# A change to a kernel

A Trainium2 kernel in Tile. Each change is traced through the code before it is run; then its result is given, and at the end why.

## The reference

~~~python
import numpy as np
import jax
import jax.numpy as jnp
def _softmax(x, axis=-1):
    return jax.nn.softmax(x, axis=axis)
def _gelu(x):
    return jax.nn.gelu(x, approximate=True)
def _silu(x):
    return jax.nn.silu(x)
def _sigmoid(x):
    return jax.nn.sigmoid(x)
def _layernorm(x, axis=-1, eps=1e-5):
    m = jnp.mean(x, axis=axis, keepdims=True)
    v = jnp.var(x, axis=axis, keepdims=True)
    return (x - m) / jnp.sqrt(v + eps)
def _scatter_add(tgt, idx, src, axis=0):
    return tgt.at[idx].add(src)
def _segment_sum(src, seg, n):
    return jax.ops.segment_sum(src, seg, n)
kernel_name = 'mk_conv_seq_d2_conv_nchw512_da11cf'
def setup_inputs(seed: int = 0):
    np.random.seed(seed)
    _w = jnp.asarray
    def _rec_inputs():
        import jax
        import jax.numpy as jnp
        _gk = jax.random.key(seed)
        x = -0.0002928 + 1 * jax.random.normal(jax.random.fold_in(_gk, 1), (8, 512, 32, 32), jnp.float32)
        return x
    x = _rec_inputs()
    def _L0_conv_setup():
        import jax, jax.numpy as jnp
        import numpy as np
        import math
        C = 512
        NUM_HEADS = 8
        HEAD_DIM = C // NUM_HEADS
        GROUPS = 8
        EPS = 1e-05
        key = jax.random.key(seed)
        ks = jax.random.split(key, 7)
        B, H, W = (8, 32, 32)
        x = jax.random.normal(ks[0], (B, C, H, W), dtype=jnp.float32)
        gn_scale = jax.random.normal(ks[1], (C,), dtype=jnp.float32) * 0.02 + 1.0
        gn_bias = jax.random.normal(ks[2], (C,), dtype=jnp.float32) * 0.02
        qkv_w = jax.random.normal(ks[3], (3 * C, C), dtype=jnp.float32) / math.sqrt(C)
        qkv_b = jax.random.normal(ks[4], (3 * C,), dtype=jnp.float32) * 0.02
        proj_w = jax.random.normal(ks[5], (C, C), dtype=jnp.float32) / math.sqrt(C)
        proj_b = jax.random.normal(ks[6], (C,), dtype=jnp.float32) * 0.02
        return {'x': x, 'gn_scale': gn_scale, 'gn_bias': gn_bias, 'qkv_w': qkv_w, 'qkv_b': qkv_b, 'proj_w': proj_w, 'proj_b': proj_b}
    _L0_conv_all = _L0_conv_setup()
    _L0_conv_in = {k: v for k, v in _L0_conv_all.items() if k in ('gn_scale', 'gn_bias', 'qkv_w', 'qkv_b', 'proj_w', 'proj_b', )}
    del _L0_conv_all
    def _L1_conv_setup():
        import jax, jax.numpy as jnp
        import numpy as np
        NUM_HEADS = 8
        NUM_GROUPS = 32
        EPS = 1e-05
        key = jax.random.key(seed)
        ks = jax.random.split(key, 7)
        B, C, H, W = (8, 512, 32, 32)
        x = jax.random.normal(ks[0], (B, C, H, W), dtype=jnp.float32)
        gn_w = jnp.ones((C,), dtype=jnp.float32)
        gn_b = jnp.zeros((C,), dtype=jnp.float32)
        qkv_w = jax.random.normal(ks[1], (3 * C, C), dtype=jnp.float32) * (1.0 / np.sqrt(C))
        qkv_b = jnp.zeros((3 * C,), dtype=jnp.float32)
        proj_w = jax.random.normal(ks[2], (C, C), dtype=jnp.float32) * (1.0 / np.sqrt(C))
        proj_b = jnp.zeros((C,), dtype=jnp.float32)
        return {'x': x, 'gn_w': gn_w, 'gn_b': gn_b, 'qkv_w': qkv_w, 'qkv_b': qkv_b, 'proj_w': proj_w, 'proj_b': proj_b}
    _L1_conv_all = _L1_conv_setup()
    _L1_conv_in = {k: v for k, v in _L1_conv_all.items() if k in ('gn_w', 'gn_b', 'qkv_w', 'qkv_b', 'proj_w', 'proj_b', )}
    del _L1_conv_all
    return {
        "x": x,
        "L0_conv_gn_scale": _L0_conv_in["gn_scale"],
        "L0_conv_gn_bias": _L0_conv_in["gn_bias"],
        "L0_conv_qkv_w": _L0_conv_in["qkv_w"],
        "L0_conv_qkv_b": _L0_conv_in["qkv_b"],
        "L0_conv_proj_w": _L0_conv_in["proj_w"],
        "L0_conv_proj_b": _L0_conv_in["proj_b"],
        "L1_conv_gn_w": _L1_conv_in["gn_w"],
        "L1_conv_gn_b": _L1_conv_in["gn_b"],
        "L1_conv_qkv_w": _L1_conv_in["qkv_w"],
        "L1_conv_qkv_b": _L1_conv_in["qkv_b"],
        "L1_conv_proj_w": _L1_conv_in["proj_w"],
        "L1_conv_proj_b": _L1_conv_in["proj_b"],
    }
def reference(x, L0_conv_gn_scale, L0_conv_gn_bias, L0_conv_qkv_w, L0_conv_qkv_b, L0_conv_proj_w, L0_conv_proj_b, L1_conv_gn_w, L1_conv_gn_b, L1_conv_qkv_w, L1_conv_qkv_b, L1_conv_proj_w, L1_conv_proj_b):
    import jax
    import jax.numpy as jnp
    def _L0_conv_ref(x, gn_scale, gn_bias, qkv_w, qkv_b, proj_w, proj_b):
        import jax, jax.numpy as jnp
        import numpy as np
        import math
        C = 512
        NUM_HEADS = 8
        HEAD_DIM = C // NUM_HEADS
        GROUPS = 8
        EPS = 1e-05
        B, C_, H, W = x.shape
        N = H * W
        residual = x
        xg = x.reshape(B, GROUPS, C_ // GROUPS * H * W)
        mean = xg.mean(axis=-1, keepdims=True)
        var = xg.var(axis=-1, keepdims=True)
        xn = ((xg - mean) * jax.lax.rsqrt(var + EPS)).reshape(B, C_, H, W)
        xn = xn * gn_scale[None, :, None, None] + gn_bias[None, :, None, None]
        xt = xn.reshape(B, C_, N)
        qkv = jnp.einsum('oc,bcn->bon', qkv_w, xt) + qkv_b[None, :, None]
        q, k, v = jnp.split(qkv, 3, axis=1)
        q = q.reshape(B, NUM_HEADS, HEAD_DIM, N)
        k = k.reshape(B, NUM_HEADS, HEAD_DIM, N)
        v = v.reshape(B, NUM_HEADS, HEAD_DIM, N)
        scale = 1.0 / math.sqrt(HEAD_DIM)
        attn = jnp.einsum('bhdi,bhdj->bhij', q, k) * scale
        attn = jax.nn.softmax(attn, axis=-1)
        out = jnp.einsum('bhij,bhdj->bhdi', attn, v)
        out = out.reshape(B, C_, N)
        out = jnp.einsum('oc,bcn->bon', proj_w, out) + proj_b[None, :, None]
        return out.reshape(B, C_, H, W) + residual
    def _L1_conv_ref(x, gn_w, gn_b, qkv_w, qkv_b, proj_w, proj_b):
        import jax, jax.numpy as jnp
        import numpy as np
        NUM_HEADS = 8
        NUM_GROUPS = 32
        EPS = 1e-05
        B, C, H, W = x.shape
        G = NUM_GROUPS
        hd = C // NUM_HEADS
        scale = hd ** (-0.5)
        xg = x.reshape(B, G, C // G, H, W)
        mean = xg.mean(axis=(2, 3, 4), keepdims=True)
        var = xg.var(axis=(2, 3, 4), keepdims=True)
        xn = ((xg - mean) * jax.lax.rsqrt(var + EPS)).reshape(B, C, H, W)
        xn = xn * gn_w[None, :, None, None] + gn_b[None, :, None, None]
        qkv = jnp.einsum('bchw,oc->bohw', xn, qkv_w) + qkv_b[None, :, None, None]
        qkv = qkv.reshape(B, 3, NUM_HEADS, hd, H * W).transpose(1, 0, 2, 4, 3)
        q, k, v = (qkv[0], qkv[1], qkv[2])
        attn = jax.nn.softmax(jnp.einsum('bhqd,bhkd->bhqk', q, k) * scale, axis=-1)
        out = jnp.einsum('bhqk,bhkd->bhqd', attn, v)
        out = out.transpose(0, 1, 3, 2).reshape(B, C, H, W)
        out = jnp.einsum('bchw,oc->bohw', out, proj_w) + proj_b[None, :, None, None]
        return out + x
    def _gn(v, G=32, eps=1e-5):
        B_, C_, H_, W_ = v.shape
        g = v.reshape(B_, G, C_ // G, H_, W_)
        m = jnp.mean(g, axis=(2, 3, 4), keepdims=True)
        s = jnp.var(g, axis=(2, 3, 4), keepdims=True)
        return ((g - m) / jnp.sqrt(s + eps)).reshape(v.shape)
    def _ln_c(v, eps=1e-6):
        m = jnp.mean(v, axis=1, keepdims=True)
        s = jnp.var(v, axis=1, keepdims=True)
        return (v - m) / jnp.sqrt(s + eps)
    def _ln_t(v, eps=1e-5):
        m = jnp.mean(v, axis=-1, keepdims=True)
        s = jnp.var(v, axis=-1, keepdims=True)
        return (v - m) / jnp.sqrt(s + eps)
    def _to_tokens(v):
        B_, C_, H_, W_ = v.shape
        return v.reshape(B_, C_, H_ * W_).transpose(0, 2, 1)
    def _from_tokens(t, like):
        B_, C_, H_, W_ = like.shape
        return t.transpose(0, 2, 1).reshape(B_, C_, H_, W_)
    x = _L0_conv_ref(x, L0_conv_gn_scale, L0_conv_gn_bias, L0_conv_qkv_w, L0_conv_qkv_b, L0_conv_proj_w, L0_conv_proj_b)
    x = _L1_conv_ref(x, L1_conv_gn_w, L1_conv_gn_b, L1_conv_qkv_w, L1_conv_qkv_b, L1_conv_proj_w, L1_conv_proj_b)
    return x
~~~

## The kernel

This version passes the check below. Parts that the changes do not touch are left out, as marked.

~~~python
import math
from collections import deque
from contextlib import ExitStack
from functools import partial
import concourse.bass as bass
import concourse.tile as tile
from concourse import mybir
from concourse.bass import ts
from concourse.masks import make_identity
F32 = mybir.dt.float32
I32 = mybir.dt.int32
AF = mybir.ActivationFunctionType
ALU = mybir.AluOpType
AX = mybir.AxisListType
DEP = mybir.DependencyInfo(mybir.DependencyClass.Sync, mybir.DependencyReason.DATA)
P = 128
HEADS = 8
EPS = 1e-5
GROUPS = (8, 32)
GAMMA, BETA, QB, KB, VB, PB = range(6)
SUM_MIN, SUM_MAX = 2.0**-20, 2.0**60
def name_of(i):
    return getattr(i, "ins", i).name
def fast_path(ctx, tc, x, qkv_wT, proj_wT, vecs, groups, out, flag):
    nc = tc.nc
    B, C, N = x.shape
    CC = C // P
    D = C // HEADS
    NT = N // P
    FD = 512
    NH = N // FD
    H = P // 2
    FD2 = FD // 2
    BL = 32
    SCALE = 1.0 / math.sqrt(D)
    INNER = (2, 3, 4)
    assert D == H and C == FD
    def pool(name, bufs, **kw):
        return ctx.enter_context(tc.tile_pool(name=name, bufs=bufs, **kw))
# ... lines 40 to 45 left out
    ppool = pool("ppool", 4)
    accpool = pool("accpool", 2)
    tpool = pool("tpool", 1)
    tmppool = pool("tmppool", 2)
    trpool = pool("trpool", 2)
    rbpool = pool("rbpool", 1)
    small = pool("small", 2)
    ps = pool("ps", 1, space=bass.MemoryType.PSUM)
    dram = pool("dram", 2, space=bass.MemoryType.DRAM)
    mids = pool("mids", 1, space=bass.MemoryType.DRAM)
    sbank = [ps.tile([P, 2, FD], F32, tag=f"s{i}", name=f"s{i}") for i in range(2)]
    apair = [ps.tile([P, 2, FD], F32, tag=f"a{i}", name=f"a{i}") for i in range(2)]
    abank = [apair[i // 2][:, i % 2, :] for i in range(4)]
    turns = [t[:, i, :] for i in range(2) for t in (*sbank, *apair)]
    vec = const.tile([P, 2, 6, CC], F32, name="vec")
    gmat = const.tile([P, 2, P], F32, name="gmat")
    ones = const.tile([P, H], F32, name="ones")
    half = const.tile([P, CC], F32, name="half")
    okay = const.tile([P, 2 * BL], F32, name="okay")
    asum = const.tile([P, 2 * B * CC], F32, name="asum")
    inner_left = [
        mids.tile([P, 2, len(INNER), 3, P], F32, tag=f"il{l}", name=f"il{l}") for l in range(2)
    ]
    mid = [mids.tile([C, N], F32, tag=f"mid{b}", name=f"mid{b}") for b in range(B)]
    units = [(l, b) for l in range(2) for b in range(B)]
    def gate(*insts):
        n = nc.tensor.nop(nofuse=True)
        n = getattr(n, "ins", n)
        for i in insts:
            tc.add_manual_dep(n, name_of(i), DEP, reason="tiles of the PE run independently")
    def load_x(u, tiles):
        l, b = units[u]
        src = x[b] if l == 0 else mid[b]
        for c in range(CC):
            nc.sync.dma_start(tiles[c], src[c * P : (c + 1) * P, :])
    def load_xn(u):
        t = xnpool.tile([P, CC, N], F32, tag="xn", name=f"xn_{u}")
        load_x(u, [t[:, c, :] for c in range(CC)])
        return t
    def load_res(u):
        tiles = [ppool.tile([P, N], F32, tag="p", name=f"x_{u}_{c}") for c in range(CC)]
        load_x(u, tiles)
        return tiles
    def load_weights(l):
        mats = []
        src = qkv_wT[l].rearrange("(c p) o -> p c o", p=P)
        for i in range(3):
            a = wpool.tile([P, CC, C], F32, tag=f"w{i}", name=f"w{i}_{l}")
            nc.sync.dma_start(a, src[:, :, i * C : (i + 1) * C])
            mats.append(a)
        return mats
    def mix_weights(l, mats, engine, first=0):
        lefts, parts = [], []
        add, sub = engine.tensor_add, engine.tensor_sub
        for i, a in enumerate(mats, first):
            a11, a12 = a[:, :2, :FD2], a[:, 2:, :FD2]
            a21, a22 = a[:, :2, FD2:], a[:, 2:, FD2:]
            s1, s2, s4 = (
                wpool.tile([P, 2, FD2], F32, tag=f"s{k}w{i}", name=f"s{k}w{i}_{l}")
                for k in (1, 2, 4)
            )
            parts += [
                partial(add, s1, a21, a22), partial(sub, s2, s1, a11),
                partial(sub, a21, a11, a21), partial(sub, s4, a12, s2),
            ]
            lefts.append({1: a11, 2: a12, 3: s4, 4: a22, 5: s1, 6: s2, 7: a21})
        return lefts, parts
    def mix_right(name, low, high):
        b11, b12 = low[:, :, :FD], low[:, :, FD:]
        b21, b22 = high[:, :, :FD], high[:, :, FD:]
        t1, t2, t4 = (
            tpool.tile([P, 2, FD], F32, tag=f"{name[0]}{k}", name=f"{name}_t{k}")
            for k in (1, 2, 4)
        )
        sub = nc.vector.tensor_sub
        parts = (
            partial(sub, t1, b12, b11), partial(sub, t2, b22, t1),
            partial(sub, t4, b21, t2), partial(sub, b12, b22, b12),
        )
        return {1: b11, 2: b21, 3: b22, 4: t4, 5: t1, 6: t2, 7: b12}, parts
    def mix_inner(u, right):
        gp = nc.gpsimd
        factors, parts = {}, []
        for k in INNER:
            b = right[k]
            b11, b12 = b[:, 0, :FD2], b[:, 0, FD2:]
            b21, b22 = b[:, 1, :FD2], b[:, 1, FD2:]
            t = ppool.tile([P, 4, FD2], F32, tag="p", name=f"r{k}_{u}")
            t1, t2, t3, t4 = (t[:, i, :] for i in range(4))
            parts += [
                partial(gp.tensor_sub, t1, b12, b11), partial(gp.tensor_sub, t2, b22, t1),
                partial(gp.tensor_sub, t3, b22, b12), partial(gp.tensor_sub, t4, b21, t2),
            ]
            factors[k] = {1: b11, 2: b21, 3: b22, 4: t4, 5: t1, 6: t2, 7: t3}
        return factors, parts
    def inner_lefts(k, left, made):
        a11, a12 = left[:, 0, :P], left[:, 1, :P]
        a21, a22 = left[:, 0, P:], left[:, 1, P:]
        s1, s2, s4 = (made[:, i, :] for i in range(3))
        return {1: a11, 2: a12, 3: s4, 4: a22, 5: s1, 6: s2, 7: a21}
    def mix_inner_left(l, lefts):
        add, sub = nc.gpsimd.tensor_add, nc.gpsimd.tensor_sub
        def part(n, k):
            t = tpool.tile([P, 2, FD], F32, tag=("o1", "o2", "o4")[n], name=f"l{k}_{l}")
            t = t.rearrange("p a b -> p (a b)")[:, : 6 * P].rearrange("p (i s o) -> p i s o", i=2, s=3)
            for i in range(2):
                left = lefts[i][k]
                a11, a12 = left[:, 0, :P], left[:, 1, :P]
                a21, a22 = left[:, 0, P:], left[:, 1, P:]
                s1, s2, s4 = (t[:, i, j, :] for j in range(3))
                add(s1, a21, a22)
                sub(s2, s1, a11)
                sub(a21, a11, a21)
                sub(s4, a12, s2)
                nc.sync.dma_start(inner_left[l][:, i, n], t[:, i])
        return [partial(part, n, k) for n, k in enumerate(INNER)]
    def load_inner_left(u):
        l, _ = units[u]
        flat = vpool.tile([P, NT, C], F32, tag="v", name=f"il_{u}").rearrange("p t o -> p (t o)")
        n = len(INNER) * 3 * P
        made = []
        for i in range(2):
            part = flat[:, i * n : (i + 1) * n].rearrange("p (k s o) -> p k s o", s=3, o=P)
            nc.sync.dma_start(part, inner_left[l][:, i])
            made.append({k: part[:, j] for j, k in enumerate(INNER)})
        return made, flat[:, NT * C - 2 * FD :].rearrange("p (a b) -> p a b", a=2)
    def load_proj(l, tag):
        w = wpool.tile([P, CC, C], F32, tag=tag, name=f"wproj_{l}_{tag}")
        nc.sync.dma_start(w, proj_wT[l].rearrange("(c p) o -> p c o", p=P))
        return w
    def norm_parts(u, xs):
        l, _ = units[u]
        st = {}
        def work(name):
            return small.tile([P, CC], F32, tag=name, name=f"{name}_{u}")
        def stats(c, h):
            if c == 0 and h == 0:
                st["stats"] = small.tile([P, CC, NH, 6], F32, tag="stats", name=f"stats_{u}")
                st["mv"] = small.tile([P, CC, 2], F32, tag="mv", name=f"mv_{u}")
            nc.vector.bn_stats(st["stats"][:, c, h, :], xs[:, c, ts(h, FD)])
        def aggregate():
            for c in range(CC):
                st["last"] = nc.vector.bn_aggr(
                    st["mv"][:, c, :], st["stats"][:, c, :, :].rearrange("p h s -> p (h s)")
                )
        def grouped(bank, rhs, *after):
            gate(*after)
            for r in range(2):
                rows = slice(r * H, (r + 1) * H)
                nc.tensor.matmul(
                    bank[rows, :CC], gmat[rows, l, rows], rhs[rows], start=True, stop=True
                )
        def means(bank, *after):
            grouped(bank, st["mv"][:, :, 0], st["last"], *after)
            mean = st["mean"] = work("mean")
            nc.vector.tensor_copy(mean, bank[:, :CC])
            d = work("d")
            nc.vector.tensor_sub(d, st["mv"][:, :, 0], mean)
            d2 = work("d2")
            nc.vector.tensor_mul(d2, d, d)
            e = st["e"] = work("e")
            st["last"] = nc.vector.tensor_add(e, d2, st["mv"][:, :, 1])
        def variances(bank, *after):
            grouped(bank, st["e"], st["last"], *after)
            var = st["var"] = work("var")
            st["last"] = nc.vector.tensor_scalar_add(var, bank[:, :CC], EPS)
            y = st["y"] = work("y")
            nc.gpsimd.tensor_tensor(y, var, half, ALU.pow)
# ... lines 214 to 229 left out
        def apply(c, h):
            cols = xs[:, c, ts(h, FD)]
            nc.scalar.activation(
                cols, cols, AF.Identity,
                bias=st["shift"][:, c : c + 1], scale=st["scale"][:, c : c + 1],
            )
        def apply_now(c):
            nc.vector.tensor_scalar(
                xs[:, c, :], xs[:, c, :], st["scale"][:, c : c + 1], st["shift"][:, c : c + 1],
                ALU.mult, ALU.add,
            )
        return st, stats, aggregate, means, variances, scales, apply, apply_now
    def norm_now(u, xs, between):
        _, stats, aggregate, means, variances, scales, apply, apply_now = norm_parts(u, xs)
# ... lines 244 to 249 left out
        for part in between:
# ... lines 251 to 259 left out
    def blocks(name, left, right, tokens, c11, others, done, u3, inner=None, rests=None):
        bx, by, bz = apair[0], sbank[0], apair[1]
        sums = []
        def products(bank, k, start, stop):
            a, b = left[k], right[k]
            for i in range(4 if tokens else 2):
                if tokens:
                    dst = bank[:, i // 2, (i % 2) * FD2 : (i % 2 + 1) * FD2]
                else:
                    dst = bank[:, i, :]
                for c in range(2):
                    at, moving = (b, a) if tokens else (a, b)
                    nc.tensor.matmul(
                        dst, at[:, c, ts(i, P)], moving[:, c, :],
                        start=start and c == 0 and not (tokens and i % 2),
                        stop=stop and c == 1, skip_group_check=True,
                    )
        def last_products(bank, k, one, two):
            if inner is None:
                products(bank, k, False, True)
                return None
            left, right = inner[k]
            one, two = one[:, 0, :FD2], two[:, 0, :FD2]
            tag = ("o1", "o2", "o4")[INNER.index(k)]
            rest = tpool.tile([P, 2, FD], F32, tag=tag, name=f"m{k}_{name}")
            def product(j, dst, start, stop):
                nc.tensor.matmul(
                    dst, left[j], right[j], start=start, stop=stop, skip_group_check=True
                )
            product(1, one, True, False)
# ... lines 290 to 294 left out
            product(5, two, True, True)
            nc.scalar.copy(rest[:, 1, FD2:], two)
            product(4, bank[:, 1, :FD2], False, True)
            product(7, one, False, True)
            nc.scalar.copy(rest[:, 1, :FD2], one)
            return rest
        def add_rest(r, h, rest):
            if rest is not None:
                add = nc.gpsimd.tensor_add
                add(rest[:, 0, FD2:], rest[:, 0, FD2:], rest[:, 1, FD2:])
                add(rest[:, 1, FD2:], rest[:, 1, :FD2], rest[:, 1, FD2:])
                rests(r, h, rest)
        def work(pool, tag, k):
            sums.append(pool.tile([P, 2, FD], F32, tag=tag, name=f"{k}_{name}"))
            return sums[-1]
# ... lines 310 to 317 left out
        rest = last_products(bx, 2, sbank[1], bz)
# ... lines 319 to 331 left out
        rest = last_products(by, 4, bx, sbank[1])
# ... lines 333 to 335 left out
        rest = last_products(bz, 3, sbank[1], bx)
        others(0, 1, bz, u2)
        add_rest(0, 1, rest)
        done(sums)
    def projections(w, rest):
        u = w.u
        l, _ = units[u]
        w.last = {"q": [], "k": [], "v": []}
        g = 0
        def done(_):
            nonlocal g
            g += 1
            for part in rest.get(g, ()):
                part()
        for sel, bias in (("q", QB), ("k", KB)):
            tiles = [
                qkpool.tile([P, N], F32, tag=sel, name=f"{sel}_{u}_{pr}") for pr in range(CC)
            ]
            def c11(bank):
                for i in range(2):
                    w.last[sel].append(
                        nc.scalar.activation(
                            tiles[i][:, :FD], bank[:, i, :], AF.Identity,
                            bias=vec[:, l, bias, i : i + 1],
                        )
                    )
            def others(r, h, bank, more):
                for i in range(2):
                    pr = 2 * r + i
                    w.last[sel].append(
                        nc.vector.scalar_tensor_tensor(
                            tiles[pr][:, ts(h, FD)], bank[:, i, :], vec[:, l, bias, pr : pr + 1],
                            more[:, i, :], ALU.add, ALU.add,
                        )
                    )
            def rests(r, h, rest):
                for i in range(2):
                    cols = tiles[2 * r + i][:, ts(h, FD)]
                    w.last[sel].append(nc.gpsimd.tensor_add(cols, cols, rest[:, i, :]))
            i = "qk".index(sel)
            left, inner, u3 = w.lefts[i], None, (ppool, "p")
            if w.inner:
                made, u3 = w.made
                inner = {
                    k: (inner_lefts(k, left[k], made[i][k]), w.inner[k]) for k in INNER
                }
            blocks(f"{sel}_{u}", left, w.right, False, c11, others, done, u3, inner, rests)
            setattr(w, sel, tiles)
        w.v = vpool.tile([P, NT, C], F32, tag="v", name=f"v_{u}")
        def of_tokens(t):
            return t.rearrange("p a (b o) -> p (a b) o", b=2)
        def v11(bank):
            w.last["v"].append(nc.scalar.copy(w.v[:, : NT // 2, :FD2], of_tokens(bank)))
        def v_others(r, h, bank, more):
            w.last["v"].append(
                nc.vector.tensor_add(
                    w.v[:, ts(h, NT // 2), ts(r, FD2)], of_tokens(bank), of_tokens(more)
                )
            )
        blocks(f"v_{u}", w.lefts[2], w.right, True, v11, v_others, done, (ppool, "p"))
    def project(w, after):
        l, b = units[w.u]
        dst = mid[b] if l == 0 else out[b]
        g = 0
        def plus(to, o, cols, more):
            return nc.vector.scalar_tensor_tensor(
                to, cols, vec[:, l, PB, o : o + 1], more, ALU.add, ALU.add
            )
        def done(sums):
            nonlocal g
            g += 1
            for i in range(2):
                if g == 2:
                    u2 = sums[1][:, i, :]
                    plus(u2, i, w.res[i][:, FD:], u2)
                elif g == 4:
                    u3 = sums[2][:, i, :]
                    plus(u3, 2 + i, w.res[2 + i][:, FD:], u3)
                elif g == 5:
                    p1 = sums[0][:, i, :]
                    plus(p1, 2 + i, w.res[2 + i][:, :FD], p1)
            after(g)
        def store(o, h):
            nc.sync.dma_start(dst[o * P : (o + 1) * P, ts(h, FD)], w.res[o][:, ts(h, FD)])
        def c11(bank):
            for i in range(2):
                cols = w.res[i][:, :FD]
                plus(cols, i, bank[:, i, :], cols)
                store(i, 0)
        def others(r, h, bank, more):
            for i in range(2):
                o = 2 * r + i
                w.evac[h] = nc.vector.tensor_add(
                    w.res[o][:, ts(h, FD)], bank[:, i, :], more[:, i, :]
                )
                store(o, h)
        w.evac = [None, None]
        blocks(f"o_{w.u}", w.left, w.right_o, False, c11, others, done, (rbpool, "rb"))
    def project_last(w, rest):
        l, b = units[w.u]
        dst = mid[b] if l == 0 else out[b]
        def products(g, c):
            o, h = divmod(g, NH)
            nc.tensor.matmul(
                turns[g], w.wproj[:, c, ts(o, P)], w.ao[c // 2][:, c % 2, ts(h, FD)],
                start=(c == 0), stop=(c == CC - 1),
            )
        for g in range(CC * NH):
            for c in range(CC - 1):
                products(g, c)
        for part in rest:
            part()
        for g in range(CC * NH):
            o, h = divmod(g, NH)
            products(g, CC - 1)
            cols = w.res[o][:, ts(h, FD)]
            nc.vector.scalar_tensor_tensor(
                cols, turns[g], vec[:, l, PB, o : o + 1], cols, ALU.add, ALU.add
            )
            nc.sync.dma_start(dst[o * P : (o + 1) * P, ts(h, FD)], cols)
    def attention(w, at_step, at_end):
        u = w.u
        w.ao = [
            aopool.tile([P, 2, N], F32, tag=f"ao{i}", name=f"ao_{u}_{i}") for i in range(2)
        ]
        n_chunks = CC * NH
        n_steps = n_chunks * NT
        state = {"exp": [], "p": [], "free": [[], []], "acc": {}}
        def scores(s):
            c, t = divmod(s, NT)
            pr, qh = divmod(c, NH)
            if s < 6:
                bank = (*sbank, apair[1])[s % 3]
                before = state["exp"][s - 3 : s - 2] if s >= 3 else []
            elif s == n_steps - 1:
                bank = apair[0]
                before = state["free"][0]
            else:
                bank = sbank[s % 2]
                before = [state["exp"][s - (3 if s < 8 else 2)]]
            if s == 0:
                before = before + w.last["q"] + w.last["k"] + (w.evac_before[:1] or w.last["v"])
            elif s == 2:
                before = before + w.evac_before
            gate(*before)
            for j in range(2):
                for e in range(2):
                    nc.tensor.matmul(
                        bank[e * H : (e + 1) * H, j, :],
                        w.k[pr][j * H : (j + 1) * H, t * P + e * H : t * P + (e + 1) * H],
                        w.q[pr][j * H : (j + 1) * H, ts(qh, FD)],
                        start=True,
                        stop=True,
                    )
            p = ppool.tile([P, 2, FD], F32, tag="p", name=f"p_{u}_{s}")
            exp = nc.scalar.activation(p, bank, AF.Exp, scale=SCALE)
            state["exp"].append(exp)
            state["p"].append(p)
            return p
        def products(s):
            p = state["p"][s]
            c, t = divmod(s, NT)
            pr, qh = divmod(c, NH)
            banks = abank[2 * (c % 2) : 2 * (c % 2) + 2]
            before = [state["exp"][s]]
            if t == 0:
                before += state["free"][c % 2]
            if s == 0:
                before += w.last["v"] + w.evac_before
            gate(*before)
            for r in range(2):
                rows = slice(r * H, (r + 1) * H)
                for j in range(2):
                    lo = pr * P + j * D
                    nc.tensor.matmul(
                        banks[r][j * H : (j + 1) * H, :],
                        w.v[rows, t, lo : lo + D],
                        p[rows, j, :],
                        start=(t == 0),
                        stop=(t == NT - 1),
                    )
        def summed(s, p):
            c, t = divmod(s, NT)
            if t == 0:
                state["first"] = p
                return
            acc = state["acc"].get(c)
            if t == 1:
                acc = accpool.tile([P, 2, FD], F32, tag="acc", name=f"acc_{u}_{c}")
                state["acc"][c] = acc
                nc.vector.tensor_add(acc, state["first"], p)
            else:
                nc.vector.tensor_add(acc, acc, p)
        def evacuate(c):
            pr, qh = divmod(c, NH)
            banks = abank[2 * (c % 2) : 2 * (c % 2) + 2]
            tmp = tmppool.tile([P, FD], F32, tag="tmp", name=f"tmp_{u}_{c}")
            i0 = nc.scalar.copy(tmp, banks[0])
            i1 = nc.vector.tensor_add(w.ao[pr // 2][:, pr % 2, ts(qh, FD)], banks[1], tmp)
            state["free"][c % 2] = [i0, i1]
        def transposed(c):
            tr = trpool.tile([P, 2, FD], F32, tag="tr", name=f"tr_{u}_{c}")
            nc.vector.transpose(tr, state["acc"].pop(c))
            state["tr"] = tr
        def reduced(c):
            pr, qh = divmod(c, NH)
            if qh == 0:
                state["red"] = small.tile([P, 2, NH, FD // BL], F32, tag="red", name=f"red_{u}_{pr}")
# ... lines 544 to 547 left out
            if qh == NH - 1:
                lt = small.tile([BL, P // BL - 1, 2 * BL], F32, tag="lt", name=f"lt_{u}_{pr}")
# ... lines 550 to 554 left out
        def reciprocals(pr):
            def work(name):
                return small.tile([BL, 2 * BL], F32, tag=name, name=f"{name}_{u}_{pr}", bufs=1)
            lt = state["lt"]
            one, two, tot, rows, rec = map(work, ("one", "two", "tot", "rows", "rec"))
            nc.vector.tensor_add(
                one, state["red"][:BL].rearrange("i j h f -> i (j h f)"), lt[:, 0, :]
            )
            nc.vector.tensor_add(two, lt[:, 1, :], lt[:, 2, :])
            nc.vector.tensor_add(tot, one, two)
            nc.vector.transpose(rows, tot)
            nc.vector.reciprocal(rec, rows)
            ok = okay[:BL]
            nc.vector.scalar_tensor_tensor(ok, tot, SUM_MAX, ok, ALU.is_le, ALU.mult)
            nc.vector.scalar_tensor_tensor(ok, tot, SUM_MIN, ok, ALU.is_ge, ALU.mult)
            drec = dram.tile([2, N], F32, tag="drec", name=f"drec_{u}_{pr}")
            nc.sync.dma_start(
                drec.rearrange("j (p i) -> p j i", i=BL), rec.rearrange("p (j i) -> p j i", i=BL)
            )
            rb = rbpool.tile([P, N], F32, tag="rb", name=f"rb_{u}_{pr}")
            for j in range(2):
                nc.sync.dma_start(
                    rb[j * H : (j + 1) * H, :], drec[j : j + 1, :].to_broadcast([H, N])
                )
            state["rb"] = rb
        def divide(pr):
            col = u * CC + pr
            nc.vector.scalar_tensor_tensor(
                w.ao[pr // 2][:, pr % 2, :], w.ao[pr // 2][:, pr % 2, :], 1.0, state["rb"], ALU.mult, ALU.mult,
                accum_out=asum[:, col : col + 1],
            )
        def add_bias(pr, h):
            cols = w.ao[pr // 2][:, pr % 2, ts(h, FD)]
            nc.scalar.activation(
                cols, cols, AF.Identity, bias=vec[:, units[u][0], VB, pr : pr + 1]
            )
# ... lines 591 to 619 left out
        reduced(n_chunks - 1)
        def divide_last():
            divide(CC - 1)
            for h in range(NH):
                add_bias(CC - 1, h)
        mixing = []
        def mix(*which):
            if not mixing:
                w.right_o, parts = mix_right(f"o_{u}", *w.ao)
                mixing.extend(parts)
            for i in which:
                mixing[i]()
        return {
            4: [lambda: reciprocals(CC - 1)], 10: [divide_last],
            17: [partial(mix, 0, 1)], 19: [partial(mix, 2)], 20: [partial(mix, 3)],
        }
    xn = load_xn(0)
    nc.sync.dma_start(vec, vecs.rearrange("p (l v c) -> p l v c", l=2, v=6))
    nc.sync.dma_start(gmat, groups.rearrange("l p m -> p l m"))
    lefts, mixing_w = mix_weights(0, load_weights(0), nc.vector)
    (left_o,), mixing_o = mix_weights(0, [load_proj(0, "wproj")], nc.vector, 3)
# ... lines 641 to 644 left out
    right, mixing = mix_right("x_0", xn[:, :2], xn[:, 2:])
    for part in mixing[:2]:
        part()
    rest = {g: mixing_w[2 * i + 2 : 2 * i + 4] for i, g in enumerate((1, 3, 5, 8, 10))}
    rest[12] = mixing_o
    old = None
    for u in range(2 * B):
        w = Unit()
        w.u, w.right, w.lefts, w.inner = u, right, lefts, None
        w.evac_before = []
        rest.setdefault(2, []).extend([mixing[3], mixing[2]])
        if u > 0:
            w.made = old.made_next
            w.inner, parts = mix_inner(u, right)
            for part in parts[:-4]:
                part()
            rest[2].extend(parts[-4:])
        if u == B + 1:
            rest[16] = mixing_o
        projections(w, rest)
        if old is not None:
            old.res = load_res(old.u)
        nxt = None
        if u + 1 < 2 * B:
# ... lines 669 to 675 left out
        if u == B - 1:
            lefts, mixing_w = mix_weights(1, load_weights(1), nc.gpsimd)
            for part in mixing_w:
                part()
        left_parts = mix_inner_left(units[u + 1][0], lefts) if u in (0, B - 1) else ()
        def stats_of(*which):
            for i in which if nxt is not None else ():
                nxt[1](i // NH, i % NH)
        if old is not None:
            old.left = left_o
            stats_after = {3: (0, 1, 2), 4: (3,), 6: (4, 5), 7: (6, 7)}
            project(old, lambda g: stats_of(*stats_after.get(g, ())))
            w.evac_before = old.evac
            if old.u == B - 1:
                (left_o,), mixing_o = mix_weights(1, [load_proj(1, "wproj")], nc.vector, 3)
        late = 1 if u == 0 else 0
        def at_step(s, state):
            if nxt is None:
# ... lines 694 to 717 left out
        def at_end():
            if u + 1 < 2 * B:
                w.made_next = load_inner_left(u + 1)
        rest = attention(w, at_step, at_end)
        old = w
    both = const.tile([P, 1], F32, name="both")
    def verdict():
        fin = small.tile([P, 2 * B * CC], F32, tag="fin", name="fin", bufs=1)
        nc.vector.tensor_scalar(fin, asum, 0.0, 0.0, ALU.mult, ALU.is_equal)
        low = small.tile([P, 2], F32, tag="low", name="low", bufs=1)
        nc.vector.tensor_reduce(low[:, 0:1], fin, AX.X, ALU.min)
        nc.vector.tensor_reduce(low[:, 1:2], okay, AX.X, ALU.min)
        nc.vector.tensor_mul(both, low[:, 0:1], low[:, 1:2])
    project_last(old, [part for g in (4, 10) for part in rest[g]] + [verdict])
    nc.tensor.matmul(turns[0][:1, :1], both, ones[:, :1], start=True, stop=True)
    nc.scalar.copy(flag, turns[0][:1, :1])
def general_path(ctx, tc, x, qkv_wT, proj_wT, vecs, groups, out):
    nc = tc.nc
    B, C, N = x.shape
    CC = C // P
    D = C // HEADS
    NT = N // P
    FD = 512
    NH = N // FD
    QC = 256
    KT = FD // P
    SCALE = 1.0 / math.sqrt(D)
    def pool(name, bufs, **kw):
        return ctx.enter_context(tc.tile_pool(name="g" + name, bufs=bufs, **kw))
# ... lines 747 to 757 left out
    def bank(name):
        return ps_1.tile([P, FD], F32, tag="bank", name="g" + name)
    vec = const.tile([P, 2, 6, CC], F32, name="gvec")
    nc.sync.dma_start(vec, vecs.rearrange("p (l v c) -> p l v c", l=2, v=6))
    gmat = const.tile([P, 2, P], F32, name="ggmat")
    nc.sync.dma_start(gmat, groups.rearrange("l p m -> p l m"))
    wqkv, wproj = [], []
    for l in range(2):
        w = const.tile([P, CC, 3 * C], F32, name=f"gwqkv_{l}")
        nc.sync.dma_start(w, qkv_wT[l].rearrange("(c p) o -> p c o", p=P))
        wqkv.append(w)
        w = const.tile([P, CC, C], F32, name=f"gwproj_{l}")
        nc.sync.dma_start(w, proj_wT[l].rearrange("(c p) o -> p c o", p=P))
        wproj.append(w)
    ident = const.tile([P, P], F32, name="gident")
    make_identity(nc, ident)
    def group_norm(l, xs):
        def work(name, *shape):
            return small.tile([P, *(shape or (CC,))], F32, tag=name, name=f"g{name}_{l}")
# ... lines 777 to 800 left out
        s1 = work("s1")
        nc.vector.tensor_mul(s1, var, r0)
        s2 = work("s2")
# ... lines 804 to 815 left out
        for c in range(CC):
            t = xnpool.tile([P, N], F32, tag="xn", name=f"gxn_{l}_{c}")
# ... lines 818 to 822 left out
    def layer(l, b, xs):
        xn = group_norm(l, xs)
        vT = []
        for t in range(NT):
# ... lines 827 to 832 left out
            v = vpool.tile([P, C], F32, tag="v", name=f"gv_{l}_{t}")
# ... lines 834 to 836 left out
        for pr in range(CC):
            q = qkpool.tile([P, N], F32, tag="q", name=f"gq_{l}_{pr}")
            k = qkpool.tile([P, N], F32, tag="k", name=f"gk_{l}_{pr}")
            ao = aopool.tile([P, N], F32, tag="ao", name=f"gao_{l}_{pr}")
# ... lines 841 to 859 left out
            for chunk in range(N // QC):
                pav = bank(f"pav_{l}_{pr}_{chunk}")
                for j in range(2):
                    rows = slice(j * D, (j + 1) * D)
                    pts = ptpool.tile([P, NT, QC], F32, tag="pts", name=f"gpts_{l}_{pr}_{chunk}_{j}")
                    for col in range(QC // P):
                        i = chunk * (QC // P) + col
                        name = f"{l}_{pr}_{i}_{j}"
                        s = ps_s.tile([P, N], F32, tag="s", name=f"gs_{name}")
# ... lines 869 to 873 left out
                        nmax = small.tile([P, 1], F32, tag="nmax", name=f"gnmax_{name}")
                        nc.vector.tensor_reduce(nmax, s, AX.X, ALU.max, negate=True)
                        p = ppool.tile([P, N], F32, tag="p", name=f"gp_{name}")
                        sums = small.tile([P, 1], F32, tag="sums", name=f"gsums_{name}")
                        nc.scalar.activation(p, s, AF.Exp, bias=nmax, accum_out=sums)
                        rsum = small.tile([P, 1], F32, tag="rsum", name=f"grsum_{name}")
# ... lines 880 to 910 left out
    with tc.For_i(0, B, 1) as b:
        xs = []
        for c in range(CC):
            t = xpool.tile([P, N], F32, tag="x", name=f"gx_{c}")
# ... lines 915 to 922 left out
def attention_blocks_kernel(tc, x, qkv_wT, proj_wT, vecs, groups, out):
    nc = tc.nc
    with tc.tile_pool(name="flag", bufs=1) as keep:
        flag = keep.tile([1, 1], I32, name="flag")
        with ExitStack() as ctx:
            ctx.enter_context(tc.manual_schedule())
            fast_path(ctx, tc, x, qkv_wT, proj_wT, vecs, groups, out, flag)
        good = nc.values_load(flag[0:1, 0:1], min_val=0, max_val=P)
        with tc.If(good < P, preferred_fallthrough_block=False):
            with ExitStack() as ctx:
                general_path(ctx, tc, x, qkv_wT, proj_wT, vecs, groups, out)
def kernel(**inputs):
# ... lines 935 to 938 left out
    B, C, H, W = given["x"].shape
# ... lines 940 to 962 left out
    aps = {
        name: nc.dram_tensor(name, a.shape, mybir.dt.from_np(a.dtype), kind="ExternalInput").ap()
        for name, a in arrays.items()
    }
    out = nc.dram_tensor("out_dram", (B, C, H * W), F32, kind="ExternalOutput").ap()
# ... lines 968 to 980 left out
~~~

## The check

Each version is built for the chip and then run in the instruction-level simulator with its race detector on. The run must end, and the outputs must be finite and agree with the reference within bounds. A version can fail by a data race, a semaphore race, a deadlock, NaN or inf, wrong values, a read of memory that it has not written, or a refusal by the build. The simulator fills memory that was never written with NaN and refuses most reads of bytes that still belong to an earlier tile. Tile gives a tile its slot at its first write; tiles of one tag take their slots in the order in which the code first writes them, while other ready work may be reordered; a deadlock over slots is found when the kernel is built.

## Change 1, to the kernel above

~~~diff
--- before.py
+++ after.py
@@ -46,7 +46,7 @@
     ppool = pool("ppool", 4)
     accpool = pool("accpool", 2)
     tpool = pool("tpool", 1)
-    tmppool = pool("tmppool", 2)
+    tmppool = pool("tmppool", 1)
     trpool = pool("trpool", 2)
     rbpool = pool("rbpool", 1)
     small = pool("small", 2)
@@ -63,9 +63,10 @@
     half = const.tile([P, CC], F32, name="half")
     okay = const.tile([P, 2 * BL], F32, name="okay")
     asum = const.tile([P, 2 * B * CC], F32, name="asum")
-    inner_left = [
-        mids.tile([P, 2, len(INNER), 3, P], F32, tag=f"il{l}", name=f"il{l}") for l in range(2)
-    ]
+    inner_left, inner_left_o = (
+        [mids.tile([P, n, len(INNER), 3, P], F32, tag=f"il{l}{n}", name=f"il{l}{n}") for l in range(2)]
+        for n in (2, 1)
+    )
     mid = [mids.tile([C, N], F32, tag=f"mid{b}", name=f"mid{b}") for b in range(B)]
     units = [(l, b) for l in range(2) for b in range(B)]
     def gate(*insts):
@@ -113,16 +114,16 @@
     def mix_right(name, low, high):
         b11, b12 = low[:, :, :FD], low[:, :, FD:]
         b21, b22 = high[:, :, :FD], high[:, :, FD:]
-        t1, t2, t4 = (
-            tpool.tile([P, 2, FD], F32, tag=f"{name[0]}{k}", name=f"{name}_t{k}")
-            for k in (1, 2, 4)
-        )
-        sub = nc.vector.tensor_sub
-        parts = (
-            partial(sub, t1, b12, b11), partial(sub, t2, b22, t1),
-            partial(sub, t4, b21, t2), partial(sub, b12, b22, b12),
-        )
-        return {1: b11, 2: b21, 3: b22, 4: t4, 5: t1, 6: t2, 7: b12}, parts
+        factors = {1: b11, 2: b21, 3: b22, 7: b12}
+        def part(i):
+            if i == 0:
+                for k, n in ((5, 1), (6, 2), (4, 4)):
+                    factors[k] = tpool.tile([P, 2, FD], F32, tag=f"{name[0]}{n}", name=f"{name}_t{n}")
+            t1, t2, t4 = (factors[k] for k in (5, 6, 4))
+            nc.vector.tensor_sub(
+                *((t1, b12, b11), (t2, b22, t1), (t4, b21, t2), (b12, b22, b12))[i]
+            )
+        return factors, [partial(part, i) for i in range(4)]
     def mix_inner(u, right):
         gp = nc.gpsimd
         factors, parts = {}, []
@@ -141,15 +142,28 @@
     def inner_lefts(k, left, made):
         a11, a12 = left[:, 0, :P], left[:, 1, :P]
         a21, a22 = left[:, 0, P:], left[:, 1, P:]
-        s1, s2, s4 = (made[:, i, :] for i in range(3))
+        s1, s2, s4 = made
         return {1: a11, 2: a12, 3: s4, 4: a22, 5: s1, 6: s2, 7: a21}
-    def mix_inner_left(l, lefts):
+    def mix_inner_o(u, right, k):
+        sub = nc.gpsimd.tensor_sub
+        b = right[k]
+        b11, b12 = b[:, 0, :FD2], b[:, 0, FD2:]
+        b21, b22 = b[:, 1, :FD2], b[:, 1, FD2:]
+        tag = {2: "x2", 3: "x1", 4: "x4"}[k]
+        t = tpool.tile([P, 4, FD2], F32, tag=tag, name=f"ro{k}_{u}")
+        t1, t2, t4 = (t[:, i, :] for i in range(3))
+        sub(t1, b12, b11)
+        sub(t2, b22, t1)
+        sub(b12, b22, b12)
+        sub(t4, b21, t2)
+        return {1: b11, 2: b21, 3: b22, 4: t4, 5: t1, 6: t2, 7: b12}, t[:, 3, :]
+    def mix_inner_left(l, lefts, dst):
         add, sub = nc.gpsimd.tensor_add, nc.gpsimd.tensor_sub
         def part(n, k):
             t = tpool.tile([P, 2, FD], F32, tag=("o1", "o2", "o4")[n], name=f"l{k}_{l}")
             t = t.rearrange("p a b -> p (a b)")[:, : 6 * P].rearrange("p (i s o) -> p i s o", i=2, s=3)
-            for i in range(2):
-                left = lefts[i][k]
+            for i, left in enumerate(lefts):
+                left = left[k]
                 a11, a12 = left[:, 0, :P], left[:, 1, :P]
                 a21, a22 = left[:, 0, P:], left[:, 1, P:]
                 s1, s2, s4 = (t[:, i, j, :] for j in range(3))
@@ -157,7 +171,7 @@
                 sub(s2, s1, a11)
                 sub(a21, a11, a21)
                 sub(s4, a12, s2)
-                nc.sync.dma_start(inner_left[l][:, i, n], t[:, i])
+                nc.sync.dma_start(dst[l][:, i, n], t[:, i])
         return [partial(part, n, k) for n, k in enumerate(INNER)]
     def load_inner_left(u):
         l, _ = units[u]
@@ -167,7 +181,7 @@
         for i in range(2):
             part = flat[:, i * n : (i + 1) * n].rearrange("p (k s o) -> p k s o", s=3, o=P)
             nc.sync.dma_start(part, inner_left[l][:, i])
-            made.append({k: part[:, j] for j, k in enumerate(INNER)})
+            made.append({k: [part[:, j, i, :] for i in range(3)] for j, k in enumerate(INNER)})
         return made, flat[:, NT * C - 2 * FD :].rearrange("p (a b) -> p a b", a=2)
     def load_proj(l, tag):
         w = wpool.tile([P, CC, C], F32, tag=tag, name=f"wproj_{l}_{tag}")
@@ -257,9 +271,10 @@
                 apply(c, h)
     class Unit:
         pass
-    def blocks(name, left, right, tokens, c11, others, done, u3, inner=None, rests=None):
+    def blocks(name, left, right, tokens, c11, others, done, u3, inner=None, rests=None,
+               rests_in=None):
         bx, by, bz = apair[0], sbank[0], apair[1]
-        sums = []
+        sums, taken = [], []
         def products(bank, k, start, stop):
             a, b = left[k], right[k]
             for i in range(4 if tokens else 2):
@@ -280,8 +295,8 @@
                 return None
             left, right = inner[k]
             one, two = one[:, 0, :FD2], two[:, 0, :FD2]
-            tag = ("o1", "o2", "o4")[INNER.index(k)]
-            rest = tpool.tile([P, 2, FD], F32, tag=tag, name=f"m{k}_{name}")
+            at, tag = rests_in[k]
+            rest = at.tile([P, 2, FD], F32, tag=tag, name=f"m{k}_{name}")
             def product(j, dst, start, stop):
                 nc.tensor.matmul(
                     dst, left[j], right[j], start=start, stop=stop, skip_group_check=True
@@ -296,7 +311,7 @@
             nc.scalar.copy(rest[:, 1, FD2:], two)
             product(4, bank[:, 1, :FD2], False, True)
             product(7, one, False, True)
-            nc.scalar.copy(rest[:, 1, :FD2], one)
+            taken.append(nc.scalar.copy(rest[:, 1, :FD2], one))
             return rest
         def add_rest(r, h, rest):
             if rest is not None:
@@ -337,6 +352,7 @@
         others(0, 1, bz, u2)
         add_rest(0, 1, rest)
         done(sums)
+        return taken[-1:]
     def projections(w, rest):
         u = w.u
         l, _ = units[u]
@@ -379,7 +395,10 @@
                 inner = {
                     k: (inner_lefts(k, left[k], made[i][k]), w.inner[k]) for k in INNER
                 }
-            blocks(f"{sel}_{u}", left, w.right, False, c11, others, done, u3, inner, rests)
+            blocks(
+                f"{sel}_{u}", left, w.right, False, c11, others, done, u3, inner, rests,
+                {k: (tpool, tag) for k, tag in zip(INNER, ("o1", "o2", "o4"))},
+            )
             setattr(w, sel, tiles)
         w.v = vpool.tile([P, NT, C], F32, tag="v", name=f"v_{u}")
         def of_tokens(t):
@@ -421,16 +440,27 @@
             for i in range(2):
                 cols = w.res[i][:, :FD]
                 plus(cols, i, bank[:, i, :], cols)
-                store(i, 0)
+                if not w.inner_o:
+                    store(i, 0)
         def others(r, h, bank, more):
             for i in range(2):
                 o = 2 * r + i
                 w.evac[h] = nc.vector.tensor_add(
                     w.res[o][:, ts(h, FD)], bank[:, i, :], more[:, i, :]
                 )
+                if not w.inner_o or (r, h) == (1, 1):
+                    store(o, h)
+        def rests(r, h, rest):
+            for i in range(2):
+                o = 2 * r + i
+                cols = w.res[o][:, ts(h, FD)]
+                nc.gpsimd.tensor_add(cols, cols, rest[:, i, :])
                 store(o, h)
         w.evac = [None, None]
-        blocks(f"o_{w.u}", w.left, w.right_o, False, c11, others, done, (rbpool, "rb"))
+        w.taken = blocks(
+            f"o_{w.u}", w.left, w.right_o, False, c11, others, done, (rbpool, "rb"), w.inner_o, rests,
+            {2: (tmppool, "tmp"), 4: (tmppool, "tmp"), 3: (accpool, "acc")},
+        )
     def project_last(w, rest):
         l, b = units[w.u]
         dst = mid[b] if l == 0 else out[b]
@@ -461,6 +491,7 @@
         n_chunks = CC * NH
         n_steps = n_chunks * NT
         state = {"exp": [], "p": [], "free": [[], []], "acc": {}}
+        tmps = tmppool.tile([P, 2, FD], F32, tag="tmp", name=f"tmp_{u}")
         def scores(s):
             c, t = divmod(s, NT)
             pr, qh = divmod(c, NH)
@@ -475,6 +506,8 @@
                 before = [state["exp"][s - (3 if s < 8 else 2)]]
             if s == 0:
                 before = before + w.last["q"] + w.last["k"] + (w.evac_before[:1] or w.last["v"])
+            elif s == 1:
+                before = before + w.taken_before
             elif s == 2:
                 before = before + w.evac_before
             gate(*before)
@@ -501,7 +534,7 @@
             if t == 0:
                 before += state["free"][c % 2]
             if s == 0:
-                before += w.last["v"] + w.evac_before
+                before += w.last["v"] + w.evac_before + w.taken_before
             gate(*before)
             for r in range(2):
                 rows = slice(r * H, (r + 1) * H)
@@ -529,7 +562,7 @@
         def evacuate(c):
             pr, qh = divmod(c, NH)
             banks = abank[2 * (c % 2) : 2 * (c % 2) + 2]
-            tmp = tmppool.tile([P, FD], F32, tag="tmp", name=f"tmp_{u}_{c}")
+            tmp = tmps[:, c % 2, :]
             i0 = nc.scalar.copy(tmp, banks[0])
             i1 = nc.vector.tensor_add(w.ao[pr // 2][:, pr % 2, ts(qh, FD)], banks[1], tmp)
             state["free"][c % 2] = [i0, i1]
@@ -622,17 +655,36 @@
             divide(CC - 1)
             for h in range(NH):
                 add_bias(CC - 1, h)
-        mixing = []
-        def mix(*which):
-            if not mixing:
-                w.right_o, parts = mix_right(f"o_{u}", *w.ao)
-                mixing.extend(parts)
-            for i in which:
-                mixing[i]()
-        return {
-            4: [lambda: reciprocals(CC - 1)], 10: [divide_last],
-            17: [partial(mix, 0, 1)], 19: [partial(mix, 2)], 20: [partial(mix, 3)],
-        }
+        w.right_o, mixing = mix_right(f"o_{u}", *w.ao)
+        w.inner_o = None
+        parts = {4: [lambda: reciprocals(CC - 1)], 10: [divide_last], 17: mixing[:2], 18: mixing[2:3],
+                 19: mixing[3:]}
+        if u in (0, B):
+            return parts
+        w.inner_o = {}
+        l, _ = units[u]
+        src = inner_left_o[l].rearrange("p i k s o -> p (i k s) o")
+        lefts = []
+        def load_left():
+            n = 2 * FD // P
+            t = trpool.tile([P, n, P], F32, tag="tr", name=f"lo_{u}")
+            nc.sync.dma_start(t, src[:, :n, :])
+            lefts.extend(t[:, i, :] for i in range(n))
+        def mix_inner(k):
+            right, room = mix_inner_o(u, w.right_o, k)
+            if k == INNER[-1]:
+                lefts.append(room[:, :P])
+                nc.sync.dma_start(lefts[-1], src[:, len(lefts) - 1, :])
+            w.inner_o[k] = right
+        def finish():
+            for i, k in enumerate(INNER):
+                w.inner_o[k] = (inner_lefts(k, w.left[k], lefts[3 * i : 3 * i + 3]), w.inner_o[k])
+        parts[15] = [load_left]
+        parts[18] += [partial(mix_inner, 2)]
+        parts[19] += [partial(mix_inner, 3)]
+        parts[20] = [partial(mix_inner, 4)]
+        w.finish = finish
+        return parts
     xn = load_xn(0)
     nc.sync.dma_start(vec, vecs.rearrange("p (l v c) -> p l v c", l=2, v=6))
     nc.sync.dma_start(gmat, groups.rearrange("l p m -> p l m"))
@@ -651,7 +703,7 @@
     for u in range(2 * B):
         w = Unit()
         w.u, w.right, w.lefts, w.inner = u, right, lefts, None
-        w.evac_before = []
+        w.evac_before, w.taken_before = [], []
         rest.setdefault(2, []).extend([mixing[3], mixing[2]])
         if u > 0:
             w.made = old.made_next
@@ -660,7 +712,7 @@
                 part()
             rest[2].extend(parts[-4:])
         if u == B + 1:
-            rest[16] = mixing_o
+            rest.setdefault(16, []).extend(mixing_o)
         projections(w, rest)
         if old is not None:
             old.res = load_res(old.u)
@@ -677,15 +729,21 @@
             lefts, mixing_w = mix_weights(1, load_weights(1), nc.gpsimd)
             for part in mixing_w:
                 part()
-        left_parts = mix_inner_left(units[u + 1][0], lefts) if u in (0, B - 1) else ()
+        left_parts = ()
+        if u in (0, B - 1):
+            left_parts = mix_inner_left(units[u + 1][0], lefts[:2], inner_left)
+        elif u in (1, B + 1):
+            left_parts = mix_inner_left(units[u][0], [left_o], inner_left_o)
         def stats_of(*which):
             for i in which if nxt is not None else ():
                 nxt[1](i // NH, i % NH)
         if old is not None:
             old.left = left_o
+            if old.inner_o is not None:
+                old.finish()
             stats_after = {3: (0, 1, 2), 4: (3,), 6: (4, 5), 7: (6, 7)}
             project(old, lambda g: stats_of(*stats_after.get(g, ())))
-            w.evac_before = old.evac
+            w.evac_before, w.taken_before = old.evac, old.taken
             if old.u == B - 1:
                 (left_o,), mixing_o = mix_weights(1, [load_proj(1, "wproj")], nc.vector, 3)
         late = 1 if u == 0 else 0
~~~

### Trace

1. Hunks in order.
- `tmppool` goes from 2 buffers to 1; its tile becomes `tmps` [P, 2, FD], one per unit.
- DRAM gains `inner_left_o`, shape [P, 1, 3, 3, P], beside `inner_left`.
- `mix_right` creates t1, t2, t4 inside part 0.
- `inner_lefts` unpacks a list. `mix_inner_o` is new, with tags x2, x1, x4. `mix_inner_left` takes its lefts and destination as arguments.
- `blocks` takes `rests_in` and returns the last ACT copy.
- `project` gains an inner level and `rests`. `scores` and `products` gain a gate on `taken_before`.
- `attention` returns new parts at 15 and 18 to 20.
- The unit loop runs left parts at u = 1 and B + 1, and calls `finish`.

2. Space. `tmp` was 2 x 2 KiB and is now 1 x 4 KiB. The ro tiles [P, 4, 256] equal the 4 KiB of x1, x2 and x4. `lo` [P, 8, 128] equals a `tr` tile. SBUF does not grow.

3. DRAM shapes. With n = 1, `dst[l][:, 0, n]` is [P, 3, P], and `t[:, 0]` is [P, 3, P]. `for i, left in enumerate(lefts)` runs once, so t[:, 1] is neither written nor read. At u = 1 the tile names l2_0 and so on repeat those of u = 0. The tag governs sharing, and no printed line looks a tile up by name.

4. Can `right[4]` be missing when `mix_inner(u, right)` reads it? Factors 5, 6 and 4 are added when part 0 runs. At u = 0, `mixing[:2]` runs before the loop. For later units the call is in left-out lines (`at_step` is partly left out). However, `rest[2]` only ever receives `mixing[3], mixing[2]`, and `mixing[2]` reads t2, so parts 0 and 1 must already run earlier. Values are in order too: the k = 4 parts come after `mixing[2]` in `rest[2]`.

5. Counting `done` calls. `stats_after` names g up to 7, so three blocks give 21; v covers 15 to 21. In `project`, u2 is finished by g = 2, u3 by g = 4, product 4 ends at g = 6, and product 3 at g = 7. u2 needs product 6, so factor 6 (tag x2) is last used by g = 2. Factor 5 (x1) is last used by g = 5, and factor 4 (x4) by g = 6. The middle of `blocks` is partly left out; these positions follow from the printed sums.

6. Does a ro tile wait on a read that comes later in the code? ro2 takes x2 at 18, which is v's g = 4, after factor 6. ro3 takes x1 at 19, v's g = 5, after factor 5. ro4 takes x4 at 20, v's g = 6, after product 4. None waits forward. The next unit's t1, t2, t4 belong to mixing that needs normalised xn, whose statistics run during `project`, so they come after the ro readers.

7. In-place order in `mix_inner_o`. At 18, `mixing[2]` reads b21 into t4, and then k = 2 overwrites the upper half of b21. At 19, `mixing[3]` reads b22 into b12, and then k = 3 overwrites part of b22. At 20, t4 of o itself is changed. Whole factors 1, 5, 6 and 7 use b11, t1, t2 and the finished b12. Factors 2, 3 and 4 are used only through `inner[k]`. Inside, t2 = b22 - t1, b12 = b22 - b12 and t4 = b21 - t2 do not depend on the old b12 after it is overwritten.

8. Nine left mixes. `n = 2 * FD // P` is 8, from src 0..7. The ninth is appended when k = 4, so `len(lefts) - 1` is 8, written into `room[:, :P]` of 256 columns. `lefts[3 * i : 3 * i + 3]` gives s1, s2, s4 of INNER[i], matching "(i k s)" with i = 1. `old.left` is set before `old.finish()`.

9. Who writes `inner_left_o` and changes `left_o`? The parts built at u = 1 (l = 0) and u = B + 1 (l = 1) change a21 of each quarter in place. `left_o` is mixed at part 12 of u = 0, or at 16 of u = B + 1. The steps that run `left_parts` are left out, but they belong to `at_step`, which is after `project(old)`. Old is then 0 or B, whose `inner_o` is None, so it reads the unchanged quarters first. Unit 1 loads its lefts in projections of u = 2, after those DRAM writes. At u = B, old is 7, still l = 0; the new `left_o` is loaded after that project.

10. Tag `tmp`, one slot: tmps of the former unit, m2, m4, tmps of this unit. m2 is read by ACT's copies and GpSimd's adds before m4's first copy in the code, provided that `add_rest(0, 0, ...)` lies in the left-out lines between products 2 and 4, where q and k need it too. `tmps` is first written in `evacuate(0)`, after m4's adds. Each half of it is written before it is read.

11. Tags `acc` and `tr`. The pools of p1 and u2 in `blocks` are left out. If both are in `acc`, p1 ends at `others(1, 0)` before m3 is first written, so m3 gets its slot; if elsewhere, `acc` has room. `lo` holds one of two `tr` slots from 15 until `project` ends; attention's transposes come later and have the other slot meanwhile. A use of `tr` inside `blocks` cannot be checked and no printed line shows one.

12. PSUM after `project`. The last inner product uses `one` = sbank[1] and `two` = bx = apair[0], both copied out by ACT, `one` last. The following scores use sbank[0] at s = 0 (gated on evac[0]), sbank[1] at s = 1 (now `taken_before`), and apair[1] at s = 2 (`evac_before`). The first `products` writes apair[0] and gates on `taken_before`. The Trainium skill's PSUM page says the ScalarE queue is strict FIFO and that an update attached to an engine instruction fires on completion, so the wait on the `one` copy also covers the earlier `two` copy. Every bank is covered.

13. Output stores. c11 no longer stores (0, 0) when inner; `rests` stores (0, 0), (1, 0) and (0, 1) after its add, and `others` stores (1, 1). Each part is stored once. GpSimd touches only `res` and `rest`, both SBUF. For non-inner units `w.inner_o` is None and the old stores remain.

14. Last unit. Of `rest`, `project_last` takes only rest[4] and rest[10], and it uses `w.ao` directly, unmixed since 17 to 20 never run. `rest.setdefault(16, [])` at B + 1 finds no key 16 and creates it.

15. Weighing. No fault was found. The riskiest new accesses are sbank[1] and apair[0] drained by ACT before 64-row PE tiles rewrite them; `before = before + w.taken_before` at s = 1 and the gate in `products` close these. Remaining doubt lies in the left-out slot users of `blocks` and in one more level of fp32 differences. The forecast is a pass.

Verdict before the run: it passes the check (chance of passing: 80 in 100).

### Result

The version passed the check. It also gave the right result on a Trainium2 chip.

## Why change 1 passed

A near version produced NaN or inf:

~~~text
NonfiniteError: mid1_122 has 65536 nan elements, 50%
~~~

From that version to this one:

~~~diff
--- before.py
+++ after.py
@@ -449,5 +449,5 @@
                     w.res[o][:, ts(h, FD)], bank[:, i, :], more[:, i, :]
                 )
-                if not w.inner_o:
+                if not w.inner_o or (r, h) == (1, 1):
                     store(o, h)
         def rests(r, h, rest):
~~~

The easiest place to break is the output stores of a unit with an inner level. There `project` skips the store in `c11`, and `rests` stores a part only where `add_rest` calls it. `INNER = (2, 3, 4)` gives three rests: the printed call for product 3 is `add_rest(0, 1, rest)`, and (0, 0) and (1, 0) fit products 2 and 4, whose calls are left out. Part (1, 1) has no rest, so only `others` can store it, through `if not w.inner_o or (r, h) == (1, 1):`.

The near version has `if not w.inner_o:` there, so for o = 2 and 3 the columns 512 to 1023 of `mid` are never written. Unit 0 has `inner_o` None, so mid1, unit 1's output, is the first one affected. One `load_x` transfer reads `src[c * P : (c + 1) * P, :]`, 128 x 1024 = 131072 elements; half, 128 x 512 = 65536, is NaN. That matches "65536 nan elements, 50%". Likely it is c = 2; the message does not name the rows. The rule that the simulator fills never-written memory with NaN is the check's. The deciding coverage is in the code.

The trace in hindsight. Step 13 decided it: "`others` stores (1, 1). Each part is stored once", the line the near version lacks. Step 15 ranked the PSUM gates as riskiest instead.

Step 4 is false in "`rest[2]` only ever receives `mixing[3], mixing[2]`": for u > 0 it also gets `parts[-4:]`, which the same step uses later. Step 7 is false in "overwrites the upper half of b21": `b[:, 0, FD2:]` is 256 of 1024 columns per partition, one quarter. Step 10 is false in "m2 is read by ACT's copies": the printed copies, such as `nc.scalar.copy(rest[:, 1, FD2:], two)`, read PSUM and write `rest`; GpSimd's adds read it. None of the three harms the verdict.

Steps 5, 6, 10, 11 and 13 rest partly on left-out lines of `blocks`, and 4 and 9 on left-out `at_step`. The pass settles the doubts in step 15 about slots and fp32 differences for the tested inputs.

To carry over. When stores move from a common callback into one that runs only for some output parts, list every (row, column) part and name the single line that stores it, including the part with no extra term.
